# A change to a kernel

A Trainium2 kernel in raw Bass. Each change is traced through the code before it is run; then its result is given, and at the end why.

## The inputs

From the reference program:

~~~python
kernel_name = 'mk_xattn_ffn_d1_seqx_r8_8334b7'
~~~

The reference program's inputs, by name, type and shape:

~~~text
x: float32 [32, 56, 128]
ctx_1024: float32 [32, 1500, 128]
mask_Bx1xSxS2_ik1: int32 [32, 1, 56, 1500]
L0_xattn_Wq: float32 [128, 128]
L0_xattn_bq: float32 [128]
L0_xattn_Wk: float32 [128, 128]
L0_xattn_bk: float32 [128]
L0_xattn_Wv: float32 [128, 128]
L0_xattn_bv: float32 [128]
L0_xattn_Wo: float32 [128, 128]
L0_xattn_bo: float32 [128]
L0_ffn_w1: float32 [512, 128]
L0_ffn_w2: float32 [128, 512]
~~~

## The kernel

This version passes the check below. Parts that the changes do not touch are left out, as marked.

~~~python
from contextlib import ExitStack
import concourse.bass as bass
from concourse import mybir
F32 = mybir.dt.float32
F32R = mybir.dt.float32r
BF16 = mybir.dt.bfloat16
I32 = mybir.dt.int32
ALU = mybir.AluOpType
ACT = mybir.ActivationFunctionType
AX = mybir.AxisListType
B, SQ, D = 32, 56, 128
SK = 1500
H = 16
HD = D // H
FF = 4 * D
KC = 125
NC = SK // KC
SEG = 4 * KC
NSEG = SK // SEG
# ... lines 20 to 44 stand in the diff
        kind = word.rstrip("0123456789")
# ... lines 46 to 59 stand in the diff
    out = []
    for slot in base:
        if AHEAD.get(slot[0], 0) in ahead and slot[0] not in OF_PAIR and slot[0] not in ("rows", "hid"):
            out.append(slot)
        out += at.get(slot, [])
# ... lines 65 to 78 stand in the diff
    "last_odd": ahead_only(ODD, (-1, 0)),
    "tail": order("own D O rows0 rows1 H G hid0 hid1 hid2 hid3 U Y"),
}
PREVIOUS = {"lead": "open", "first_even": "lead", "first_odd": "first_even", "even": "odd", "odd": "even",
            "last_even": "odd", "last_odd": "last_even", "tail": "last_odd"}
# ... lines 84 to 90 stand in the diff
    return bank
BANK = {how: banks(FLAT[how]) for how in PASS}
def uses(how, bank):
    return sum(b == bank for b in BANK[how].values())
def fills_before(how, i, bank):
    first = sum(uses(h, bank) for h in ("open", "lead", "first_even", "first_odd"))
    body = uses("even", bank) + uses("odd", bank)
    if how in ("even", "odd"):
        return first + (i - 1) * body + (uses("even", bank) if how == "odd" else 0)
    order = ["open", "lead", "first_even", "first_odd", None, "last_even", "last_odd", "tail"]
    return sum((B // 2 - 2) * body if h is None else uses(h, bank) for h in order[:order.index(how)])
def before(how, slot):
    bank, at = BANK[how][slot], FLAT[how].index(slot)
# ... lines 104 to 110 left out
def xattn_ffn(nc, x, ctx_in, mask, wq, bq, wk, bk, wv, bv, wo, bo, w1, w2, out):
    es = ExitStack()
    with es:
        def sb(name, shape, dt=F32):
            return es.enter_context(nc.sbuf_tensor(name, shape, dt))
        def sem(name):
            return es.enter_context(nc.semaphore(name))
        ident = sb("ident", [128, 128])
        ident_bf = sb("ident_bf", [128, 128], BF16)
# ... lines 120 to 127 stand in the diff
        bv_sb = sb("bv_sb", [D, 1])
        wo_sb = sb("wo_sb", [D, D])
# ... lines 130 to 143 left out
        wtern_bf = sb("wtern_bf", [128, 2, FF], BF16)
        x_rows = sb("x_rows", [PAIR, NT, D])
# ... lines 146 to 173 stand in the diff
        attn = sb("attn", [128, 2, 2, SQ])
        row_n = sb("row_n", [PAIR, 1, D])
# ... lines 176 to 184 left out
        ps_s = es.enter_context(nc.psum_tensor("ps_s", [128, NS, 512], F32))
        ps_v = es.enter_context(nc.psum_tensor("ps_v", [128, 512], F32))
        ps_p = es.enter_context(nc.psum_tensor("ps_p", [128, NBANK, 512], F32))
        x_loaded = [sem("x_loaded0"), sem("x_loaded_rest")]
        wq_loaded = sem("wq_loaded")
# ... lines 190 to 193 left out
        ff_loaded = sem("ff_loaded")
        ctx_loaded = [sem("ctx_loaded0"), sem("ctx_loaded1")]
# ... lines 196 to 201 stand in the diff
        k_hi_ready = sem("k_hi_ready")
        k_lo_ready = sem("k_lo_ready")
        vals_ready = sem("vals_ready")
        mask_biased = sem("mask_biased")
        mask_summed = sem("mask_summed")
        some_found = sem("some_found")
# ... lines 208 to 216 stand in the diff
        shift_placed = [sem("shift_placed0"), sem("shift_placed1")]
        scores_ready = sem("scores_ready")
        exp_done = sem("exp_done")
        pv_done = sem("pv_done")
# ... lines 221 to 230 left out
        xn_copied = sem("xn_copied")
        q_copied = sem("q_copied")
# ... lines 233 to 246 left out
        out_ready = sem("out_ready")
        stored = sem("stored")
        def batch(i, off=0):
            return 2 * i + off, i + off // 2, off % 2
        def later(bt, n):
            b, k, p = bt
            return b + n, k + (p + n) // 2, (p + n) % 2
        def wait(e, semaphore, value):
            if not isinstance(value, int) or value > 0:
                e.wait_ge(semaphore, value)
        ctx_flat = ctx_in.rearrange("b k d -> (b k d)")
        mask_flat = mask.rearrange("b a q k -> (b a q k)")
# ... lines 259 to 272 left out
        def wait_bank_free(e, slot, how, st):
            last, ago = before(how, slot)
            if last is not None:
                e.wait_ge(left_bank[last[0]], number(last, later(st, -ago)))
        def wait_bank_full(e, slot, how, st):
            k = BANK[how][slot]
            turn = FLAT[how][:FLAT[how].index(slot) + 1]
            e.wait_ge(bank_full[k], fills_before(how, st[1], k) + sum(BANK[how][s] == k for s in turn))
        def steps(e, step):
            step(batch(0, 0), "first_even")
            step(batch(0, 1), "first_odd")
            with e.Fori(1, B // 2 - 1) as i:
                step(batch(i, 0), "even")
                step(batch(i, 1), "odd")
            step(batch(B // 2 - 1, 0), "last_even")
            step(batch(B // 2 - 1, 1), "last_odd")
# ... lines 289 to 325 stand in the diff
                if not isinstance(t, int):
                    at, added = sp.snap(at), sp.snap(added)
                sp.wait_ge(out_ready, added)
                src = x_flat[:, bass.ds(t * D if isinstance(t, int) else sp.snap(t * D), D)]
                sp.dma_start(out_flat[bass.ds(at, rows)].rearrange("(r d) -> r d", d=D), src).then_inc(stored, 16)
            def step(bt):
                b, k, p = bt
                loop = not isinstance(b, int)
                if loop or b + 3 < B:
                    load(later(bt, 3))
                if p == 1 and (loop or b > 1):
# ... lines 337 to 351 stand in the diff
            sp.dma_start(wv_sb[:], wv).then_inc(wv_loaded, 16)
            sp.dma_start(w1_sb[:], w1.rearrange("(a p) i -> p a i", p=128)).then_inc(ff_loaded, 16)
            sp.dma_start(w2_sb[:], w2).then_inc(ff_loaded, 16)
# ... lines 355 to 361 stand in the diff
                for g in range(4):
# ... lines 363 to 369 stand in the diff
                step(batch(i, 0))
                step(batch(i, 1))
            for off in range(4):
# ... lines 373 to 379 stand in the diff
        def _(pool):
            made = 0
            def put(ins):
                nonlocal made
                made += 1
                ins.then_inc(zeroed, 1)
                pool.wait_ge(zeroed, made)
            put(pool.memset(ident[:], 0.0))
            put(pool.affine_select(out=ident[:], in_=ident[:], compare_op=ALU.not_equal, fill=1.0,
                                   base=0, pattern=[[-1, 128]], channel_multiplier=1))
            put(pool.tensor_copy(ident_bf[:], ident[:]))
# ... lines 391 to 396 stand in the diff
                for base, mult in ((0, 1), (HD - 1, -1)):
                    put(pool.affine_select(out=part, in_=part, compare_op=ALU.is_ge, fill=0.0, base=base,
                                           pattern=[[-HD * mult, HH], [0, SQ]], channel_multiplier=mult))
            put(pool.memset(every_eight[:], 1.0))
            for base, mult in ((0, 1), (HD - 1, -1)):
                put(pool.affine_select(out=every_eight[:], in_=every_eight[:], compare_op=ALU.is_ge, fill=0.0,
                                       base=base, pattern=[[-HD * mult, 2 * HD]], channel_multiplier=mult))
            for a in range(2):
# ... lines 405 to 421 stand in the diff
                def put_q(ins):
# ... lines 423 to 447 stand in the diff
            pool.wait_ge(xn_ready, NGRP)
            pool.wait_ge(bo_folded, 1)
            bo_b = bo_sb[:].rearrange("p (a d) -> p a d", a=1).to_broadcast([PAIR, NT, D])
            pool.tensor_tensor(x_rows[:], x_rows[:], bo_b, ALU.add).then_inc(bo_added, 1)
# ... lines 452 to 457 left out
        def _(act):
            act.dma_start(ctx_sb[:, 0], ctx_flat[0:SK * D].rearrange("(c k d) -> k c d", k=KC, d=D))\
# ... lines 460 to 473 stand in the diff
                if kind not in "TKVXG":
                    return
                bank = ps_p[:, BANK[how][slot], :]
                wait_bank_full(act, slot, how, st)
                if kind == "T":
                    act.activation(ctx_t[:, p, n * SEG:(n + 1) * SEG], bank[:, 0:SEG], ACT.Copy)\
# ... lines 480 to 499 stand in the diff
                b, k, p = bt
# ... lines 501 to 507 stand in the diff
                act.activation(wtern[:, 0, :], w1_sb[:].rearrange("p a i -> p (a i)"), ACT.Abs,
                               accum_out=wsum[:, 0:1]).then_inc(wsum_ready, 1)
                act.activation(wtern[:, 1, :], w2_sb[:], ACT.Abs, accum_out=wsum[:, 1:2]).then_inc(wsum_ready, 1)
            def step(bt, how):
# ... lines 512 to 518 stand in the diff
                        sum_weights()
                    elif kind in BANKED:
# ... lines 521 to 527 left out
        def _(pe):
            pe.wait_ge(consts, 1)
            def fill(slot, how, st):
                kind, n = slot
                b, k, p = later(st, AHEAD.get(kind, 0))
                t = pair_of(st)
                bank = ps_p[:, BANK[how][slot], :]
# ... lines 535 to 541 stand in the diff
                if kind == "W":
                    pe.wait_ge(wtern_ready, n + 1)
                if kind == "V" and n == 0 and how == "lead":
# ... lines 545 to 565 left out
                if kind == "K":
                    pe.wait_ge(ctx_t_ready, NSEG * b + n + 1)
# ... lines 568 to 579 stand in the diff
                if kind == "T":
                    for c in range(4):
                        mm = pe.transpose(bank[:, c * KC:(c + 1) * KC], ctx_sb[:, p, 4 * n + c, :],
                                          ident[0:KC, 0:KC])
                elif kind == "K":
                    mm = pe.matmul(bank[:, 0:SEG], wk_sb[:], ctx_t[:, p, n * SEG:(n + 1) * SEG], start=True, stop=True)
                elif kind == "V":
                    for c in range(4):
                        at = (4 * n + c) * KC
# ... lines 589 to 617 stand in the diff
                    for a in range(4):
                        mm = pe.transpose(bank.bitcast(BF16)[:, a * D:(a + 1) * D],
                                          wtern_bf[:, n, a * D:(a + 1) * D], ident_bf[:])
                elif kind == "O":
                    for half in range(2):
                        mm = pe.matmul(bank[0:PAIR, 0:D], attn[:, half].rearrange("p b q -> p (b q)"),
                                       wo_rows[:, half, :], start=(half == 0), stop=(half == 1))
                elif kind == "D":
                    mm = pe.matmul(bank[:, 0:2 * SQ], den_of_row[:], pv_own[:].rearrange("p t q -> p (t q)"),
# ... lines 627 to 629 left out
                elif kind == "H":
                    mm = pe.transpose(bank.bitcast(BF16)[:, 0:PAIR], row_q[:], ident_bf[0:PAIR, 0:PAIR])
                elif kind == "G":
                    mm = pe.matmul(bank[0:PAIR, :], row_t[:], w1t[:], start=True, stop=True)
                elif kind == "U":
                    for a in range(FF // D):
                        mm = pe.transpose(bank.bitcast(BF16)[:, a * PAIR:(a + 1) * PAIR],
                                          hid_q[:, a * D:(a + 1) * D], ident_bf[0:PAIR, 0:PAIR])
                else:
                    for a in range(FF // D):
# ... lines 640 to 674 stand in the diff
                    wait(pe, pv_taken, b)
                pe.wait_ge(vals_ready, NSEG * b + n + 1)
                pe.wait_ge(exp_done, 2 * (NC * b + NG * (n + 1)))
                for c in range(NG * n, NG * (n + 1)):
# ... lines 679 to 692 stand in the diff
                        close_score(bt, n)
                    elif kind == "P":
# ... lines 695 to 702 left out
        def _(dve):
            def chain(semaphore, passed):
                count = 0
                def link(*linked):
                    nonlocal count
                    for ins in linked:
                        ins.then_inc(semaphore, 1)
# ... lines 710 to 727 left out
            def norm_group(g):
                dve.wait_ge(x_loaded[min(g, 1)], 16)
                if g > 1:
                    dve.wait_ge(xn_copied, g - 1)
# ... lines 732 to 735 left out
                ins.then_inc(xn_ready, 1)
# ... lines 737 to 761 left out
            def quantise_hidden(st, part):
# ... lines 763 to 767 left out
                def link(ins):
                    nonlocal hid_done
                    hid_done += 1
                    ins.then_inc(hid_step, 1)
# ... lines 772 to 778 left out
                elif part == 2:
                    dve.tensor_scalar(hid_stat[:, 4:5], hid_stat[:, 1:2], wscale[0:PAIR, 1:2], 1.0 / 127.0,
                                      ALU.mult, ALU.mult)
# ... lines 782 to 802 stand in the diff
                b, k, p = later(st, AHEAD.get(kind, 0))
                t = pair_of(st)
# ... lines 805 to 837 stand in the diff
                        .then_inc(wsum_taken, 1)
                    dve.wait_ge(wsum_taken, 1)
# ... lines 840 to 845 left out
                elif kind == "W":
                    wait_bank_full(dve, slot, how, st)
                    dst = (w1t[:], w2t[:].rearrange("p a o -> p (a o)"))[n]
                    dve.tensor_scalar(dst, bank.bitcast(BF16)[:, 0:FF], -1.0, None, ALU.max).then_inc(wt_copied, 1)
                elif kind == "D":
                    if p == 0:
                        wait(dve, x1_ready, k)
                    wait_bank_full(dve, slot, how, st)
                    dve.reciprocal(recip[:].rearrange("p t q -> p (t q)"), bank[:, 0:2 * SQ]).then_inc(norm_step, 1)
                    dve.wait_ge(norm_step, b + 1)
                    dve.tensor_tensor(attn[:, :, p, :], pv_own[:], recip[:], ALU.mult).then_inc(attn_ready, 1)
                elif kind == "B":
                    wait_bank_full(dve, slot, how, st)
                    dve.tensor_tensor(bo_sb[:], bank[0:PAIR, 0:D], bo_sb[:], ALU.add).then_inc(bo_folded, 1)
                elif kind == "O":
# ... lines 861 to 866 left out
                    dve.tensor_tensor(rows, bank[0:PAIR, 0:D], rows, ALU.add).then_inc(x1_ready, 1)
# ... lines 868 to 875 left out
                elif kind == "Y":
                    wait_bank_full(dve, slot, how, st)
                    if not isinstance(t, int):
                        rows = x_flat[:, bass.ds(t * D, D)]
                    else:
                        rows = x_rows[:, t, :]
                    dve.scalar_tensor_tensor(out=rows, in0=bank[0:PAIR, 0:D], scalar=hid_stat[:, 4:5], in1=rows,
                                             op0=ALU.mult, op1=ALU.add).then_inc(out_ready, 1)
# ... lines 884 to 890 stand in the diff
                dve.wait_ge(pv_done, NSEG * (b + 1))
                wait(dve, attn_ready, b)
                dve.tensor_scalar(pv_own[:], half[0], own_half[:, 0:1], None, ALU.mult).then_inc(pv_half, 1)
                dve.wait_ge(pv_half, b + 1)
                dve.scalar_tensor_tensor(out=pv_own[:], in0=half[1], scalar=own_half[:, 1:2], in1=pv_own[:],
                                         op0=ALU.mult, op1=ALU.add).then_inc(pv_taken, 1)
            def step(st, how):
                for slot in PASS[how]:
                    kind, n = slot
                    if kind == "own":
                        own_values(later(st, -1))
                    elif kind == "some":
                        find_some(later(st, 2))
# ... lines 904 to 910 stand in the diff
                        quantise_hidden(st, n)
                    elif kind == "norm":
                        norm_group(n)
# ... lines 914 to 920 stand in the diff
            step(batch(-1, 0), "open")
            step(batch(-1, 1), "lead")
            dve.wait_ge(wo_loaded, 16 * N_WO)
            dve.tensor_scalar(wo_bv[:], wo_sb[:], bv_sb[:, 0:1], None, ALU.mult).then_inc(wo_scaled, 1)
# ... lines 925 to 944 left out
    for i, (shape, dtype) in enumerate(_OUTS):
# ... lines 946 to 951 left out
~~~

## The check

Each version is built for the chip and then run in the instruction-level simulator with its race detector on. The run must end, and the outputs must be finite and agree with the reference within bounds. A version can fail by a data race, a semaphore race, a deadlock, NaN or inf, wrong values, a read of memory that it has not written, or a refusal by the build. The simulator fills memory that was never written with NaN and refuses most reads of bytes that still belong to an earlier tile. The race detector takes semaphore waits and drains, with what follows from them, as order. Queue order serves between TensorE's matmuls and transposes, except in the row-tile case below; on another engine it does not order a compute instruction's write after an earlier compute instruction's read, whatever the distance. It also counts as data races, when nothing orders them, two engines on one PSUM bank and 32-partition quadrant, reads included; two matmuls from different row tiles of one tiling mode into one bank and quadrant; and two Pool instructions in which different Q7 cores both read or both write the same 16 partitions, the cores being counted from each operand's start partition. A wait on an engine's compute instruction covers its earlier compute instructions. Most reads of SBUF or PSUM bytes last written under another tensor's name are refused, padding included.

## Change 1, to the kernel above

~~~diff
--- before.py
+++ after.py
@@ -20,25 +20,27 @@
 HH = H // 2
 HC = HH * SQ
 HR = HH * HD
-ONE = HR + SQ
 PAIR = 2 * SQ
-NBLK = H * SQ // 128
-MID = NBLK // 2
+SLOT = 64
+NPAIR = H // 2
+MROWS = SLOT + SQ
+NM = NPAIR * NSEG
 NV = H // 2
 VT = 4 * HD
 VH = 2 * HD
 NT = B * SQ // PAIR
+NGRP = 4
 BIG = float(2 ** 30)
+LOWEST = -3.0e38
 MAGIC = 1.5 * 2 ** 23
 EPS = 1e-5
 RSQRT_BITS = float(0x5F3759DF)
 AHEAD = {"T": 2, "K": 2, "F": 2, "V": 1, "M": 1, "R": 1, "D": -1,
          "k": 2, "sum": 2, "some": 2, "bias": 2, "neg": 1, "own": -1}
-NGRP = 4
 OF_PAIR = "OHGUY"
 BANKED = "TKFVMRDOHGUYXQZWB"
 TAKEN_BY_DVE = "kFMRQZWDBOHUY"
-COUNT = {"T": 3, "K": 3, "F": 1, "V": 3, "M": 21, "R": 1, "D": 1}
+COUNT = {"T": 3, "K": 3, "F": 1, "V": 3, "M": NM, "R": 1, "D": 1}
 def order(text):
     tokens = []
     for word in text.split():
@@ -46,14 +48,14 @@
         tokens.append((kind, int(word[len(kind):] or 0)))
     return tokens
 EVEN = order("""
-    own T0 s0 s1 s2 D0 f0 T1 f1 f2 M0 S3 M1 M2 S4 M3 M4 S5 S6 S7 M5 S8 sum M6 S9 M7 M8 O0 rows S10
-    T2 M9 S11 k0 K0 S12 M10 S13 P0 M11 S14 M12 S15 M13 M14 S16 some P1 M15 M16 M17 M18 S17 F0 S18 K1
-    M19 S19 S20 k1 M20 neg V0 K2 R0 S21 S22 k2 bias S23 V1 V2 rows1 P2
+    own s0 T0 T1 D0 f0 M0 M1 M2 M3 S1 V0 O0 S2 T2 M4 M5 M6 M7 S3 rows S4 K0 k0 M8 M9 M10 M11 S5 V1 bias0
+    P0 S6 sum some F0 M12 M13 M14 M15 S7 V2 S8 K1 k1 rows1 M16 M17 M18 M19 S9 P1 bias1 S10 M20 M21 M22 M23
+    S11 neg K2 k2 R0 bias2 P2
 """)
 ODD = order("""
-    s0 s1 own s2 T0 T1 f0 f1 M0 f2 M1 M2 M3 S3 H0 S4 S5 M4 S6 S7 M5 sum M6 M7 S8 S9 M8 T2 M9 K0 G0
-    S10 k0 M10 M11 P0 hid M12 hid1 S11 D0 S12 K1 M13 k1 S13 S14 M14 K2 hid2 S15 S16 hid3 M15 S17 S18
-    S19 k2 U0 M16 S20 S21 M17 S22 M18 M19 M20 neg P1 Y0 R0 S23 some bias V0 F0 V1 P2 V2
+    own s0 T0 T1 D0 f0 M0 M1 M2 M3 S1 V0 H0 S2 T2 M4 M5 M6 M7 S3 G0 S4 K0 k0 M8 M9 M10 M11 S5 V1 bias0 hid
+    P0 S6 sum some F0 hid1 M12 M13 M14 M15 S7 V2 hid2 S8 K1 k1 hid3 M16 M17 M18 M19 S9 P1 U0 bias1 S10 M20 M21 M22 M23
+    S11 neg K2 k2 R0 Y0 bias2 P2
 """)
 def with_more(base, more, ahead=(-1, 0, 1, 2)):
     at = {order(word)[0]: order(text) for word, text in more.items()}
@@ -65,14 +67,14 @@
     return out
 def ahead_only(base, ahead):
     return [slot for slot in base if AHEAD.get(slot[0], 0) in ahead]
-LEAD = "T0 T1 T2 " + " ".join(f"M{n}" for n in range(21)) + """ neg R sum some F K0 k0 K1 k1 K2 k2
-    V0 V1 V2 bias"""
+LEAD = "T0 T1 T2 " + " ".join(f"M{n}" for n in range(NM)) + """ neg R sum some F K0 k0 K1 k1 K2 k2
+    V0 V1 V2 bias0 bias1 bias2"""
 PASS = {
-    "open": order("T0 T1 T2 X0 Q0 Q1 sum some F K0 k0 K1 k1 K2 k2 bias"),
+    "open": order("T0 T1 T2 X0 Q0 K0 k0 K1 k1 K2 k2 sum some F bias0 bias1 bias2"),
     "lead": order(LEAD),
-    "first_even": with_more(EVEN, {"s1": "norm1", "S5": "X1 norm2", "S7": "Q2", "S9": "Q3 abs", "S11": "B", "k1": "X2", "S21": "Q4", "S23": "Q5",
-                             "M20": "Z"}, ahead=(0, 1, 2)),
-    "first_odd": with_more(ODD, {"s1": "norm3", "S5": "W0", "S7": "W1", "S11": "X3", "k1": "Q6", "S21": "Q7"}),
+    "first_even": with_more(EVEN, {"S1": "norm1", "S2": "X1 norm2", "S3": "Q1", "S4": "abs", "S5": "B", "K1": "X2", "S10": "Q2",
+                             "M23": "Z"}, ahead=(0, 1, 2)),
+    "first_odd": with_more(ODD, {"S1": "norm3", "S2": "W0", "S3": "W1", "S5": "X3", "K1": "Q3"}),
     "even": EVEN,
     "odd": ODD,
     "last_even": ahead_only(EVEN, (-1, 0, 1)),
@@ -84,7 +86,7 @@
 NBANK = 4
 NS = 3
 NG = 4
-NP = 6
+NP = NC
 FLAT = {how: [s for s in PASS[how] if s[0] in BANKED] for how in PASS}
 def banks(slots):
     bank = {s: (n - len(slots)) % NBANK for n, s in enumerate(slots)}
@@ -120,8 +122,8 @@
         ones_bf = sb("ones_bf", [128, 128], BF16)
         ones_f = sb("ones_f", [128, 128])
         head_of_row = sb("head_of_row", [128, HH, SQ])
-        wq_sb = sb("wq_sb", [D, 2, 2, HR])
-        bq_sb = sb("bq_sb", [D, 2])
+        wq_sb = sb("wq_sb", [D, D])
+        bq_sb = sb("bq_sb", [D, 1])
         wk_sb = sb("wk_sb", [D, D])
         bk_sb = sb("bk_sb", [D, 1])
         wv_sb = sb("wv_sb", [D, D])
@@ -146,28 +148,28 @@
         xn = sb("xn", [PAIR, 2, 4, D])
         xn_stat = sb("xn_stat", [PAIR, 12, 4])
         xnt = sb("xnt", [D, 2, 4 * PAIR])
-        q_dup = sb("q_dup", [128, 2, B * SQ])
+        q_all = sb("q_all", [D, B * SQ])
         ctx_sb = sb("ctx_sb", [KC, 2, NC, D])
         mask_sb = sb("mask_sb", [128, 2, SK], I32)
         ctx_t = sb("ctx_t", [D, 2, SK])
-        k_hi = sb("k_hi", [D, SK], F32R)
-        k_lo = sb("k_lo", [D, SK], F32R)
-        keys1 = sb("keys1", [128, 2, 2, SK], F32R)
-        keys2 = sb("keys2", [128, 2, 2, SK], F32R)
-        vals = sb("vals", [KC, NC, NV, 2, VH])
-        qry1 = sb("qry1", [128, 2, 2, HC], F32R)
-        qry2 = sb("qry2", [128, 2, 2, HC], F32R)
+        k_hi = sb("k_hi", [D, 2, SK], F32R)
+        k_lo = sb("k_lo", [D, 2, SK], F32R)
+        mask_bias = sb("mask_bias", [128, 2, SK], F32R)
+        vals = sb("vals", [KC, 2, NC, NV, 2, VH])
+        qry_hi = sb("qry_hi", [D, 2, HH, SLOT], F32R)
+        qry_lo = sb("qry_lo", [D, 2, HH, SQ], F32R)
+        own_query = sb("own_query", [128, 2, HH, SQ], F32R)
         mask_sum_junk = sb("mask_sum_junk", [128, SK], BF16)
         mask_sum = sb("mask_sum", [128, 1])
         some_key = sb("some_key", [128, 1])
         some_diag = sb("some_diag", [128, SQ], BF16)
-        q_flag = sb("q_flag", [128, 2, SQ])
-        q_hi = sb("q_hi", [HR, 2, SQ], F32R)
-        q_lohi = sb("q_lohi", [128, 2, SQ], F32R)
-        seg_max = sb("seg_max", [128, NBLK, NSEG])
-        neg_max = sb("neg_max", [128, NBLK])
-        qry_mid = sb("qry_mid", [128, 2, 2, 128], F32R)
-        shift = sb("shift", [NBLK, 128], F32R)
+        q_flag = sb("q_flag", [D, SQ])
+        q_hi = sb("q_hi", [D, SQ], F32R)
+        q_lo = sb("q_lo", [D, SQ], F32R)
+        max_junk = sb("max_junk", [128, NBANK, SEG], BF16)
+        seg_max = sb("seg_max", [128, NPAIR, NSEG])
+        neg_max = sb("neg_max", [128, NPAIR])
+        shift = sb("shift", [NPAIR, 2, SLOT], F32R)
         probs = sb("probs", [KC, NP, 2, HC])
         pv_own = sb("pv_own", [128, 2, SQ])
         recip = sb("recip", [128, 2, SQ])
@@ -196,6 +198,7 @@
         mask_loaded = [sem("mask_loaded0"), sem("mask_loaded1")]
         zeroed = sem("zeroed")
         consts = sem("consts")
+        mask_edge = sem("mask_edge")
         filled = sem("filled")
         bank_full = [sem(f"bank_full{k}") for k in range(NBANK)]
         ctx_t_ready = sem("ctx_t_ready")
@@ -208,9 +211,7 @@
         some_diag_ready = sem("some_diag_ready")
         q_flag_ready = sem("q_flag_ready")
         q_step = sem("q_step")
-        keys1_placed = [[sem(f"keys1_placed{p}_half{h}") for h in range(2)] for p in range(2)]
-        keys2_hi_placed = [sem("keys2_hi_placed0"), sem("keys2_hi_placed1")]
-        keys2_lo_placed = [sem("keys2_lo_placed0"), sem("keys2_lo_placed1")]
+        seg_begun = sem("seg_begun")
         seg_done = sem("seg_done")
         neg_max_ready = sem("neg_max_ready")
         shift_ready = sem("shift_ready")
@@ -289,37 +290,29 @@
         block = es.enter_context(nc.Block())
         @block.sync
         def _(sp):
-            def copy(dst, src):
-                return sp.dma_start(dst.bitcast(F32), src.bitcast(F32))
+            def load_mask(dst_b, p):
+                src = mask_flat[bass.ds(dst_b, SQ * SK)].rearrange("(q k) -> q k", k=SK)
+                for at in (0, SLOT):
+                    sp.dma_start(mask_sb[at:at + SQ, p, :], src).then_inc(mask_loaded[p], 16)
             def load(bt):
                 b, k, p = bt
                 at_ctx, at_mask = b * (SK * D), b * (SQ * SK)
-                turned, biased = NSEG * (b - 1), b - 1
+                turned, biased = NSEG * (b - 1), NSEG * (b - 1)
                 if not isinstance(b, int):
                     at_ctx, at_mask = sp.snap(at_ctx), sp.snap(at_mask)
-                    turned, biased = sp.snap(turned), sp.snap(biased)
+                    turned = biased = sp.snap(turned)
                 wait(sp, ctx_t_ready, turned)
                 src = ctx_flat[bass.ds(at_ctx, SK * D)].rearrange("(c k d) -> k c d", k=KC, d=D)
                 sp.dma_start(ctx_sb[:, p], src).then_inc(ctx_loaded[p], 16)
                 wait(sp, mask_biased, biased)
-                src = mask_flat[bass.ds(at_mask, SQ * SK)].rearrange("(q k) -> q k", k=SK)
-                sp.dma_start(mask_sb[HR:ONE, p, :], src).then_inc(mask_loaded[p], 16)
-            def place_keys(bt):
-                b, k, p = bt
-                sp.wait_ge(k_lo_ready, NSEG * (b + 1))
-                wait(sp, scores_ready, 2 * NC * b - 2 * NC)
+                load_mask(at_mask, p)
+            def place_shift(bt):
+                b, k, p = bt
+                sp.wait_ge(shift_ready, b + 1)
                 for h in range(2):
-                    copy(keys1[0:HR, p, h, :], k_hi[HR * h:HR * (h + 1), :]).then_inc(keys1_placed[p][h], 16)
-                sp.wait_ge(mask_biased, b + 1)
-                copy(keys1[HR:ONE, p, 1, :], keys1[HR:ONE, p, 0, :]).then_inc(keys1_placed[p][1], 16)
-                for h in range(2):
-                    copy(keys2[0:HR, p, h, :], k_hi[HR * h:HR * (h + 1), :]).then_inc(keys2_hi_placed[p], 16)
-                for h in range(2):
-                    copy(keys2[HR:128, p, h, :], k_lo[HR * h:HR * (h + 1), :]).then_inc(keys2_lo_placed[p], 16)
-            def place_shift(bt):
-                b, k, p = bt
-                sp.wait_ge(shift_ready, b + 1)
-                sp.dma_start(qry1[ONE:ONE + 1, p, :, :].bitcast(F32), shift[:].bitcast(F32)).then_inc(shift_placed[p], 16)
+                    row = SLOT * h + SQ
+                    sp.dma_start(own_query[row:row + 1, p, :, :].bitcast(F32),
+                                 shift[4 * h:4 * (h + 1), :, 0:SQ].bitcast(F32)).then_inc(shift_placed[p], 16)
             def store(bt):
                 t, rows = pair_of(bt), PAIR * D
                 at, added = t * rows, t + 1
@@ -337,15 +330,12 @@
                     store(bt)
                 if loop or b + 1 < B:
                     place_shift(later(bt, 1))
-                if loop or b + 2 < B:
-                    place_keys(later(bt, 2))
             x_groups = x_v.rearrange("t p d -> p t d")
             sp.dma_start(x_rows[:, 0:4], x_groups[:, 0:4]).then_inc(x_loaded[0], 16)
-            for d in range(2):
-                sp.dma_start(wq_sb[:, :, d, :], wq.rearrange("k (h n) -> k h n", h=2)).then_inc(wq_loaded, 16)
-                for h in range(2):
-                    sp.dma_start(bq_sb[HR * d:HR * (d + 1), h:h + 1],
-                                 bq[HR * h:HR * (h + 1)].rearrange("(p a) -> p a", a=1)).then_inc(wq_loaded, 16)
+            sp.dma_start(wq_sb[:], wq).then_inc(wq_loaded, 16)
+            sp.dma_start(bq_sb[:], bq.rearrange("(p a) -> p a", a=1)).then_inc(wq_loaded, 16)
+            sp.wait_ge(mask_edge, 2)
+            load_mask(0, 0)
             sp.wait_ge(ctx_loaded[0], 16)
             load(batch(0, 1))
             sp.dma_start(x_rows[:, 4:NT], x_groups[:, 4:NT]).then_inc(x_loaded[1], 16)
@@ -355,7 +345,6 @@
             sp.dma_start(wo_sb[:], wo).then_inc(wo_loaded, 16)
             sp.dma_start(bv_sb[:], bv.rearrange("(p a) -> p a", a=1)).then_inc(wo_loaded, 16)
             sp.dma_start(bo_sb[:], bo.rearrange("(a d) -> a d", a=1).to_broadcast([PAIR, D])).then_inc(wo_loaded, 16)
-            place_keys(batch(0, 0))
             load(batch(0, 2))
             sp.wait_ge(halves_known, 1)
             for t in range(2):
@@ -363,7 +352,6 @@
                     at = VH * (4 * t + g)
                     sp.dma_start(wo_rows[VT * g:VT * g + VH, t, :], wo[at:at + VH, :]).then_inc(wo_rows_loaded, 16)
             place_shift(batch(0, 0))
-            place_keys(batch(0, 1))
             step(batch(0, 0))
             step(batch(0, 1))
             with sp.Fori(1, B // 2 - 2) as i:
@@ -373,7 +361,7 @@
                 step(batch(B // 2 - 2, off))
             store(batch(B // 2, 1))
             sp.wait_ge(stored, 16 * NT)
-        N_WQ = 6
+        N_WQ = 2
         N_WO = 3
         N_WO_ROWS = 8
         @block.gpsimd
@@ -391,6 +379,9 @@
             put(pool.memset(ones_f[:], 1.0))
             pool.tensor_copy(ones_bf[:], ones_f[:]).then_inc(consts, 1)
             pool.wait_ge(consts, 1)
+            for n, at in enumerate((32, 96)):
+                pool.memset(mask_sb[at:at + 32, :, :], 0).then_inc(mask_edge, 1)
+                pool.wait_ge(mask_edge, n + 1)
             put(pool.memset(head_of_row[:], 1.0))
             for d in range(2):
                 part = head_of_row[HR * d:HR * (d + 1)]
@@ -405,17 +396,12 @@
                 put(pool.tensor_copy(den_of_row[:].rearrange("p (g a r) -> p g a r", g=4, a=2)[:, :, a, :],
                                      ident[:].rearrange("p (g a r) -> p g a r", g=4, a=2)[:, :, 1, :]))
             pool.memset(wo_rows[:], 0.0).then_inc(halves_known, 1)
-            put(pool.memset(qry_mid[:].bitcast(F32), 0.0))
-            for p in range(2):
-                for h in range(2):
-                    src = ident[HR:ONE, HR:ONE].rearrange("p (a q) -> p a q", a=1).to_broadcast([SQ, HH, SQ])
-                    put(pool.tensor_copy(qry1[HR:ONE, p, h, :].rearrange("p (a q) -> p a q", a=HH), src))
-                for h in range(2):
-                    ins = pool.memset(keys1[96:128, p, h, :].bitcast(F32), 1.0)
-                    if h == 0:
-                        put(ins)
-                ins.then_inc(filled, 1)
-                pool.wait_ge(filled, p + 1)
+            put(pool.memset(qry_hi[:].bitcast(F32), 0.0))
+            for at in (0, SLOT):
+                src = ident[at:at + SQ, at:at + SQ].rearrange("p (a q) -> p a q", a=1).to_broadcast([SQ, HH, SQ])
+                for p in range(2):
+                    pool.tensor_copy(own_query[at:at + SQ, p, :, :], src).then_inc(filled, 1)
+                    pool.wait_ge(filled, 2 * (at // SLOT) + p + 1)
             def q_blocks(bt):
                 b, k, p = bt
                 n = 0
@@ -423,25 +409,15 @@
                     nonlocal n
                     n += 1
                     ins.then_inc(q_step, 1)
-                    pool.wait_ge(q_step, 12 * b + n)
+                    pool.wait_ge(q_step, 4 * b + n)
                 def heads_of(ap):
-                    return ap.bitcast(F32).rearrange("p (a q) -> p a q", a=1).to_broadcast([ap.shape[0], HH, SQ])
+                    return ap.bitcast(F32).rearrange("p (a q) -> p a q", a=1).to_broadcast([D, HH, SQ])
                 pool.wait_ge(q_flag_ready, b + 1)
-                for h in range(2):
-                    for dst, at in ((q_hi, slice(0, HR)), (q_lohi, slice(HR, 128))):
-                        put_q(pool.tensor_tensor(dst[at, h, :], q_flag[at, h, :], ones_f[at, 0:SQ], ALU.mult))
-                    put_q(pool.tensor_tensor(q_lohi[0:HR, h, :], q_flag[0:HR, h, :], q_hi[:, h, :].bitcast(F32),
-                                             ALU.subtract))
-                wait(pool, scores_ready, 2 * NC * (b - 1))
-                for h in range(2):
-                    put_q(pool.tensor_tensor(qry1[0:HR, p, h, :].rearrange("p (a q) -> p a q", a=HH),
-                                             head_of_row[0:HR], heads_of(q_hi[:, h, :]), ALU.mult))
-                    cols = slice(128 * MID, HC) if h == 0 else slice(0, 128 * (MID + 1) - HC)
-                    put_q(pool.tensor_tensor(qry_mid[0:ONE, p, h, 64 * h:64 * (h + 1)],
-                                             qry1[0:ONE, p, h, cols].bitcast(F32), ones_f[0:ONE, 0:64], ALU.mult))
-                for h in range(2):
-                    put_q(pool.tensor_tensor(qry2[:, p, h, :].rearrange("p (a q) -> p a q", a=HH),
-                                             head_of_row[:], heads_of(q_lohi[:, h, :]), ALU.mult))
+                put_q(pool.tensor_tensor(q_hi[:], q_flag[:], ones_f[:, 0:SQ], ALU.mult))
+                put_q(pool.tensor_tensor(q_lo[:], q_flag[:], q_hi[:].bitcast(F32), ALU.subtract))
+                wait(pool, scores_ready, NC * (b - 1))
+                put_q(pool.tensor_tensor(qry_hi[:, p, :, 0:SQ], head_of_row[:], heads_of(q_hi[:]), ALU.mult))
+                put_q(pool.tensor_tensor(qry_lo[:, p, :, :], head_of_row[:], heads_of(q_lo[:]), ALU.mult))
             q_blocks(batch(0, 0))
             q_blocks(batch(0, 1))
             q_blocks(batch(0, 2))
@@ -460,14 +436,12 @@
                 .then_inc(ctx_loaded[0], 16)
             act.dma_start(wk_sb[:], wk).then_inc(wk_loaded, 16)
             act.dma_start(bk_sb[:], bk.rearrange("(p a) -> p a", a=1)).then_inc(wk_loaded, 16)
-            act.dma_start(mask_sb[HR:ONE, 0, :], mask_flat[0:SQ * SK].rearrange("(q k) -> q k", k=SK))\
-                .then_inc(mask_loaded[0], 16)
             def sum_mask(bt):
                 b, k, p = bt
-                act.wait_ge(mask_loaded[p], 16 * (k + 1))
+                act.wait_ge(mask_loaded[p], 32 * (k + 1))
                 wait(act, some_found, b)
-                act.activation(mask_sum_junk[HR:ONE, :], mask_sb[HR:ONE, p, :], ACT.Abs,
-                               accum_out=mask_sum[HR:ONE, :]).then_inc(mask_summed, 1)
+                act.activation(mask_sum_junk[0:SQ, :], mask_sb[0:SQ, p, :], ACT.Abs,
+                               accum_out=mask_sum[0:SQ, :]).then_inc(mask_summed, 1)
             def take(slot, how, st):
                 kind, n = slot
                 b, k, p = later(st, AHEAD.get(kind, 0))
@@ -480,20 +454,17 @@
                         .then_inc(ctx_t_ready, 1)
                 elif kind == "X":
                     if n >= 2:
-                        act.wait_ge(q_copied, 2 * n - 2)
+                        act.wait_ge(q_copied, n - 1)
                     act.activation(xnt[:, n % 2, :], bank[:, 0:4 * PAIR], ACT.Copy).then_inc(xn_copied, 1)
                 elif kind == "G":
                     act.activation(gelu, bank[0:PAIR, :], ACT.Gelu, scale=row_stat[:, 13:14]).then_inc(gelu_done, 1)
                 elif kind == "K":
-                    if n == 0:
-                        wait(act, keys1_placed[1 - p][0], 16 * (k + p))
-                        wait(act, keys1_placed[1 - p][1], 32 * (k + p))
-                        wait(act, keys2_hi_placed[1 - p], 32 * (k + p))
-                    act.activation(k_hi[:, n * SEG:(n + 1) * SEG], bank[:, 0:SEG], ACT.Identity,
+                    wait(act, scores_ready, NC * (b - 2) + NG * (n + 1))
+                    act.activation(k_hi[:, p, n * SEG:(n + 1) * SEG], bank[:, 0:SEG], ACT.Identity,
                                    bias=bk_sb[:, 0:1]).then_inc(k_hi_ready, 1)
                 else:
-                    wait(act, pv_done, NSEG * (b - 1) + n + 1)
-                    act.activation(vals[:, 4 * n:4 * n + 4, :, 0, :].rearrange("p c v r -> p (c v) r"),
+                    wait(act, pv_done, NSEG * (b - 2) + n + 1)
+                    act.activation(vals[:, p, 4 * n:4 * n + 4, :, 0, :].rearrange("p c v r -> p (c v) r"),
                                    bank[0:KC, :].rearrange("p (v r) -> p v r", r=VH), ACT.Copy)\
                         .then_inc(vals_ready, 1)
             def exp(bt, j):
@@ -501,7 +472,7 @@
                 c, h = divmod(j, 2)
                 if h == 0:
                     wait(act, pv_done, NSEG * b + (c - NP) // NG + 1)
-                act.wait_ge(scores_ready, 2 * NC * b + j + 1)
+                act.wait_ge(scores_ready, NC * b + c + 1)
                 act.activation(probs[:, c % NP, h], ps_s[0:KC, j % NS, 0:HC], ACT.Exp).then_inc(exp_done, 1)
             def sum_weights():
                 act.wait_ge(ff_loaded, 32)
@@ -512,7 +483,8 @@
                 for slot in PASS[how]:
                     kind, n = slot
                     if kind in ("S", "f"):
-                        exp(bt, n)
+                        exp(bt, 2 * n)
+                        exp(bt, 2 * n + 1)
                     elif kind == "sum":
                         sum_mask(later(bt, 2))
                     elif kind == "abs":
@@ -535,7 +507,7 @@
                 if kind == "X":
                     pe.wait_ge(xn_ready, n + 1)
                 if kind == "Q":
-                    pe.wait_ge(xn_copied, n // 2 + 1)
+                    pe.wait_ge(xn_copied, n + 1)
                     pe.wait_ge(wq_loaded, 16 * N_WQ)
                 if kind == "Z":
                     pe.wait_ge(wsum_ready, 2)
@@ -568,12 +540,9 @@
                 if kind == "F":
                     pe.wait_ge(some_diag_ready, b + 1)
                 if kind == "M" and n == 0:
-                    pe.wait_ge(mask_biased, b + 1)
-                    pe.wait_ge(keys1_placed[p][0], 16 * (k + 1))
-                    pe.wait_ge(q_step, 12 * b + 7)
-                if kind == "M" and n == MID * NSEG:
-                    pe.wait_ge(keys1_placed[p][1], 32 * (k + 1))
-                    pe.wait_ge(q_step, 12 * b + 10)
+                    pe.wait_ge(q_step, 4 * b + 3)
+                if kind == "M" and n % NPAIR == 0:
+                    pe.wait_ge(k_hi_ready, NSEG * b + n // NPAIR + 1)
                 if kind == "R":
                     pe.wait_ge(neg_max_ready, b + 1)
                 wait_bank_free(pe, slot, how, st)
@@ -589,29 +558,21 @@
                         mm = pe.matmul(bank[0:KC, c * D:(c + 1) * D], ctx_t[:, p, at:at + KC], wv_sb[:],
                                        start=True, stop=True)
                 elif kind == "F":
-                    mm = pe.matmul(bank[:, 0:SQ], ones_bf[HR:ONE, :], some_diag[HR:ONE, :], start=True, stop=True)
+                    mm = pe.matmul(bank[:, 0:SQ], ones_bf[0:SQ, :], some_diag[0:SQ, :], start=True, stop=True)
                 elif kind == "M":
-                    m, s = divmod(n, NSEG)
-                    at = slice(s * SEG, (s + 1) * SEG)
-                    if m == MID:
-                        mm = pe.matmul(bank[:, 0:SEG], qry_mid[0:ONE, p, 0, :], keys1[0:ONE, p, 0, at],
-                                       start=True, stop=False)
-                        mm = pe.matmul(bank[:, 0:SEG], qry_mid[0:ONE, p, 1, :], keys1[0:ONE, p, 1, at],
-                                       start=False, stop=True)
-                    else:
-                        h = m // (MID + 1)
-                        cols = slice(128 * m - HC * h, 128 * (m + 1) - HC * h)
-                        mm = pe.matmul(bank[:, 0:SEG], qry1[0:ONE, p, h, cols], keys1[0:ONE, p, h, at],
-                                       start=True, stop=True)
+                    s, j = divmod(n, NPAIR)
+                    r, g = divmod(j, 4)
+                    rows, a = slice(32 * g, 32 * (g + 1)), 4 * (g % 2) + 2 * r
+                    mm = pe.matmul(bank[0:MROWS, 0:SEG],
+                                   qry_hi[rows, p, a:a + 2, :].rearrange("p a q -> p (a q)")[:, 0:MROWS],
+                                   k_hi[rows, p, s * SEG:(s + 1) * SEG], start=True, stop=True)
                 elif kind == "R":
-                    mm = pe.transpose(bank[0:NBLK, 0:128], neg_max[:], ident[:])
+                    mm = pe.transpose(bank[0:NPAIR, 0:MROWS], neg_max[0:MROWS, :], ident[0:MROWS, 0:MROWS])
                 elif kind == "X":
                     for r in range(4):
                         mm = pe.transpose(bank[:, r * PAIR:(r + 1) * PAIR], xn[:, n % 2, r, :], ident[0:PAIR, 0:PAIR])
                 elif kind == "Q":
-                    g, h = divmod(n, 2)
-                    mm = pe.matmul(bank[:, 0:4 * PAIR], wq_sb[:, h].rearrange("p a n -> p (a n)"),
-                                   xnt[:, g % 2, :], start=True, stop=True)
+                    mm = pe.matmul(bank[:, 0:4 * PAIR], wq_sb[:], xnt[:, n % 2, :], start=True, stop=True)
                 elif kind == "Z":
                     mm = pe.matmul(bank[:, 0:2], ones_f[:], wsum[:], start=True, stop=True)
                 elif kind == "W":
@@ -640,35 +601,37 @@
                         mm = pe.matmul(bank[0:PAIR, 0:D], hid_t[:, a, :], w2t[:, a, :],
                                        start=(a == 0), stop=(a == FF // D - 1))
                 mm.then_inc(bank_full[BANK[how][slot]], 1)
-            def first_pass(bt, c, h, start):
-                b, k, p = bt
-                return pe.matmul(ps_s[0:KC, (2 * c + h) % NS, 0:HC], keys1[0:ONE + 1, p, h, c * KC:(c + 1) * KC],
-                                 qry1[0:ONE + 1, p, h, :], start=start, stop=not start)
-            def second_pass(bt, c, h, start):
-                b, k, p = bt
-                return pe.matmul(ps_s[0:KC, (2 * c + h) % NS, 0:HC], keys2[:, p, h, c * KC:(c + 1) * KC],
-                                 qry2[:, p, h, :], start=start, stop=not start)
-            def score(bt, j):
-                b, k, p = bt
-                c, h = divmod(j, 2)
-                wait(pe, exp_done, 2 * NC * b + j - NS + 1)
-                first_pass(bt, c, h, True)
-                second_pass(bt, c, h, False).then_inc(scores_ready, 1)
-            def open_score(bt, j):
-                b, k, p = bt
-                c, h = divmod(j, 2)
-                if j == 0:
-                    pe.wait_ge(keys2_hi_placed[p], 32 * (k + 1))
-                    pe.wait_ge(keys2_lo_placed[p], 32 * (k + 1))
-                    pe.wait_ge(q_step, 12 * (b + 1))
-                wait(pe, exp_done, 2 * NC * b + j - NS + 1)
-                second_pass(bt, c, h, True)
-            def close_score(bt, j):
-                b, k, p = bt
-                c, h = divmod(j, 2)
-                if j == 0:
-                    pe.wait_ge(shift_placed[p], 16 * (k + 1))
-                first_pass(bt, c, h, False).then_inc(scores_ready, 1)
+            def score(bt, c, first, last):
+                b, k, p = bt
+                at = slice(c * KC, (c + 1) * KC)
+                hi, lo, bias = k_hi[:, p, at], k_lo[:, p, at], mask_bias[:, p, at]
+                q_hi_of, q_lo_of = qry_hi[:, p, :, 0:SQ], qry_lo[:, p, :, :]
+                products = [(hi, q_hi_of, HR), (lo, q_hi_of, HR), (hi, q_lo_of, HR),
+                            (bias, own_query[:, p, :, :], SQ + 1)]
+                for n in range(first, last):
+                    key, query, rows = products[n]
+                    for h in range(2):
+                        part = slice(SLOT * h, SLOT * h + rows)
+                        mm = pe.matmul(ps_s[0:KC, (2 * c + h) % NS, 0:HC].rearrange("k (a q) -> k a q", a=HH),
+                                       key[part, :], query[part], start=(n == 0), stop=(n == 3))
+                return mm
+            def open_score(bt, c):
+                b, k, p = bt
+                if c == 0:
+                    pe.wait_ge(q_step, 4 * (b + 1))
+                if c % NG == 0:
+                    pe.wait_ge(k_lo_ready, NSEG * b + c // NG + 1)
+                wait(pe, exp_done, 2 * (NC * b + c) - 1)
+                score(bt, c, 0, 3)
+            def close_score(bt, c):
+                b, k, p = bt
+                if c == 0:
+                    pe.wait_ge(shift_placed[p], 32 * (k + 1))
+                if c == 0 and isinstance(b, int) and b < 2:
+                    pe.wait_ge(filled, 4)
+                if c % NG == 0:
+                    pe.wait_ge(mask_biased, NSEG * b + c // NG + 1)
+                score(bt, c, 3, 4).then_inc(scores_ready, 1)
             def values(bt, n):
                 b, k, p = bt
                 if n == 0:
@@ -679,14 +642,15 @@
                     for t in range(NV):
                         r, col = 32 * (t % 4), PAIR * (t // 4)
                         src = probs[:, c % NP].rearrange("p h n -> p (h n)")[:, t * PAIR:(t + 1) * PAIR]
-                        mm = pe.matmul(ps_v[r:r + VT, col:col + PAIR], vals[:, c, t].rearrange("p a r -> p (a r)"), src,
+                        mm = pe.matmul(ps_v[r:r + VT, col:col + PAIR], vals[:, p, c, t].rearrange("p a r -> p (a r)"), src,
                                        start=(c == 0 and t < 4), stop=(c == NC - 1), skip_group_check=True)
                 mm.then_inc(pv_done, 1)
             def step(bt, how):
                 for slot in PASS[how]:
                     kind, n = slot
                     if kind == "S":
-                        score(bt, n)
+                        open_score(bt, n)
+                        close_score(bt, n)
                     elif kind == "s":
                         open_score(bt, n)
                     elif kind == "f":
@@ -782,21 +746,23 @@
                     link(dve.tensor_scalar(hid_scaled, gelu, hid_stat[:, 3:4], MAGIC, ALU.mult, ALU.add))
                 else:
                     dve.tensor_scalar(hid_q[:], hid_scaled, MAGIC, None, ALU.subtract).then_inc(hid_q_ready, 1)
-            def bias_mask(bt):
-                b, k, p = bt
-                dve.wait_ge(mask_loaded[p], 16 * (k + 1))
-                if isinstance(b, int) and b < 2:
-                    dve.wait_ge(filled, b + 1)
-                wait(dve, scores_ready, 2 * NC * (b - 1))
-                dve.tensor_scalar(keys1[HR:ONE, p, 0, :], mask_sb[HR:ONE, p, :], 0.0, -BIG,
+            def bias_mask(bt, n):
+                b, k, p = bt
+                at = slice(n * SEG, (n + 1) * SEG)
+                if n == 0:
+                    dve.wait_ge(mask_loaded[p], 32 * (k + 1))
+                    if isinstance(b, int) and b < 2:
+                        dve.wait_ge(mask_edge, 2)
+                wait(dve, scores_ready, NC * (b - 2) + NG * (n + 1))
+                dve.tensor_scalar(mask_bias[0:MROWS + 1, p, at], mask_sb[0:MROWS + 1, p, at], 0.0, -BIG,
                                   ALU.is_equal, ALU.mult).then_inc(mask_biased, 1)
             def find_some(bt):
                 b, k, p = bt
                 dve.wait_ge(mask_summed, b + 1)
-                dve.tensor_scalar(some_key[HR:ONE, :], mask_sum[HR:ONE, :], 0.5, None, ALU.is_gt)\
+                dve.tensor_scalar(some_key[0:SQ, :], mask_sum[0:SQ, :], 0.5, None, ALU.is_gt)\
                     .then_inc(some_found, 1)
                 dve.wait_ge(some_found, b + 1)
-                dve.tensor_scalar(some_diag[HR:ONE, :], ident[HR:ONE, HR:ONE], some_key[HR:ONE, 0:1], None, ALU.mult)\
+                dve.tensor_scalar(some_diag[0:SQ, :], ident[0:SQ, 0:SQ], some_key[0:SQ, 0:1], None, ALU.mult)\
                     .then_inc(some_diag_ready, 1)
             def take(slot, how, st):
                 kind, n = slot
@@ -805,33 +771,35 @@
                 bank = ps_p[:, BANK[how]["K" if kind == "k" else kind, n], :]
                 if kind == "k":
                     dve.wait_ge(k_hi_ready, NSEG * b + n + 1)
-                    if n == 0:
-                        wait(dve, keys2_lo_placed[1 - p], 32 * (k + p))
                     at = slice(n * SEG, (n + 1) * SEG)
-                    dve.scalar_tensor_tensor(out=k_lo[:, at], in0=bank[:, 0:SEG], scalar=bk_sb[:, 0:1],
-                                             in1=k_hi[:, at].bitcast(F32), op0=ALU.add, op1=ALU.subtract)\
+                    dve.scalar_tensor_tensor(out=k_lo[:, p, at], in0=bank[:, 0:SEG], scalar=bk_sb[:, 0:1],
+                                             in1=k_hi[:, p, at].bitcast(F32), op0=ALU.add, op1=ALU.subtract)\
                         .then_inc(k_lo_ready, 1)
                 elif kind == "F":
                     wait_bank_full(dve, slot, how, st)
-                    wait(dve, q_step, 12 * b - 6)
-                    for h in range(2):
-                        ins = dve.tensor_tensor(q_flag[:, h, :], q_dup[:, h, bass.ds(b * SQ, SQ)], bank[:, 0:SQ],
-                                                ALU.mult)
-                    ins.then_inc(q_flag_ready, 1)
+                    wait(dve, q_step, 4 * b - 2)
+                    dve.tensor_tensor(q_flag[:], q_all[:, bass.ds(b * SQ, SQ)], bank[:, 0:SQ], ALU.mult)\
+                        .then_inc(q_flag_ready, 1)
                 elif kind == "M":
-                    m, s = divmod(n, NSEG)
-                    wait_bank_full(dve, slot, how, st)
-                    dve.tensor_reduce(seg_max[:, m, s:s + 1], bank[:, 0:SEG], AX.X, ALU.max)\
+                    s, j = divmod(n, NPAIR)
+                    r, g = divmod(j, 4)
+                    if j == 0:
+                        dve.wait_ge(mask_biased, NSEG * b + s + 1)
+                    wait_bank_full(dve, slot, how, st)
+                    dve.sem_inc(seg_begun, 1)
+                    dve.tensor_tensor_reduce(max_junk[0:MROWS, BANK[how][slot], :], bank[0:MROWS, 0:SEG],
+                                             mask_bias[0:MROWS, p, s * SEG:(s + 1) * SEG].bitcast(F32), 1.0, LOWEST,
+                                             ALU.add, ALU.max, seg_max[0:MROWS, 2 * g + r, s:s + 1])\
                         .then_inc(seg_done, 1)
                 elif kind == "R":
                     wait_bank_full(dve, slot, how, st)
-                    wait(dve, shift_placed[1 - p], 16 * (k + p))
-                    dve.tensor_copy(shift[:], bank[0:NBLK, 0:128]).then_inc(shift_ready, 1)
+                    wait(dve, shift_placed[1 - p], 32 * (k + p))
+                    dve.tensor_scalar(shift[:].rearrange("j s q -> j (s q)")[:, 0:MROWS], bank[0:NPAIR, 0:MROWS],
+                                      -1.0 / BIG, None, ALU.mult).then_inc(shift_ready, 1)
                 elif kind == "Q":
-                    g, h = divmod(n, 2)
-                    wait_bank_full(dve, slot, how, st)
-                    dve.tensor_scalar(q_dup[:, h, g * 4 * PAIR:(g + 1) * 4 * PAIR], bank[:, 0:4 * PAIR],
-                                      bq_sb[:, h:h + 1], float(HD) ** -0.5, ALU.add, ALU.mult).then_inc(q_copied, 1)
+                    wait_bank_full(dve, slot, how, st)
+                    dve.tensor_scalar(q_all[:, n * 4 * PAIR:(n + 1) * 4 * PAIR], bank[:, 0:4 * PAIR],
+                                      bq_sb[:, 0:1], float(HD) ** -0.5, ALU.add, ALU.mult).then_inc(q_copied, 1)
                 elif kind == "Z":
                     wait_bank_full(dve, slot, how, st)
                     dve.tensor_scalar(wscale[:], bank[:, 0:2], 1.0 / (D * FF), EPS, ALU.mult, ALU.max)\
@@ -884,7 +852,8 @@
             def turn_max(bt):
                 b, k, p = bt
                 dve.wait_ge(seg_done, COUNT["M"] * (b + 1))
-                dve.tensor_reduce(neg_max[:], seg_max[:], AX.X, ALU.max, negate=True).then_inc(neg_max_ready, 1)
+                dve.tensor_reduce(neg_max[0:MROWS], seg_max[0:MROWS], AX.X, ALU.max, negate=True)\
+                    .then_inc(neg_max_ready, 1)
             def own_values(bt):
                 b, k, p = bt
                 half = [ps_v[:, 0:2 * PAIR].rearrange("p (t j q) -> p t j q", t=2, j=2)[:, :, j, :] for j in range(2)]
@@ -904,7 +873,7 @@
                     elif kind == "neg":
                         turn_max(later(st, 1))
                     elif kind == "bias":
-                        bias_mask(later(st, 2))
+                        bias_mask(later(st, 2), n)
                     elif kind == "rows":
                         quantise_rows(st, n)
                     elif kind == "hid":
@@ -914,7 +883,8 @@
                     elif kind in TAKEN_BY_DVE:
                         take(slot, how, st)
             norm_group(0)
-            dve.memset(vals[:].rearrange("k c v a r -> k (c v) a r")[:, :, 1, :], 1.0)
+            for p in range(2):
+                dve.memset(vals[:, p].rearrange("k c v a r -> k (c v) a r")[:, :, 1, :], 1.0)
             dve.wait_ge(wq_loaded, 16 * N_WQ)
             dve.wait_ge(wk_loaded, 32)
             dve.wait_ge(consts, 1)
~~~

### Trace

1. The diff, hunk by hunk.
- Constants: SLOT=64, NPAIR=8, MROWS=120, NM=24, NP=12, COUNT["M"]=24.
- Pass orders: EVEN, ODD, LEAD, open and the `with_more` insertions are rewritten. `S` now means one key chunk with both halves, and `bias` comes in three parts.
- SBUF: `keys1`, `keys2`, `qry1`, `qry2`, `qry_mid` go. `k_hi`, `k_lo`, `vals` are doubled, and `mask_bias`, `qry_hi`, `qry_lo`, `own_query`, `max_junk` arrive.
- Semaphores: the key placement ones go, `mask_edge` and `seg_begun` arrive.
- SP: two mask copies, two shift rows, no key copies.
- Pool: edge memsets, identity rows, four `q_step` per batch.
- ACT: segment waits on `scores_ready` and `pv_done`.
- PE: M uses 32-row operands, scores use 64-row operands.
- DVE: bias by segment, max through `tensor_tensor_reduce`, scaled shift.

2. Space. Old changed buffers: keys 48000, queries 14336, `k_hi`/`k_lo` 12000, `vals` 12288, `q_dup` 14336, `probs` 21504, the rest about 5000, so about 127500 bytes per partition. New: 12000·3 + 24576 + 4096+3584+3584 + 7168 + 43008 + 4000 + about 1800 = about 127800. There is almost no growth.

3. Head indexing. M n=13 gives s=1, j=5, r=1, g=1: rows 32..63, a=4+2=6. Rows 32..63 hold local heads 4..7, so heads 6 and 7 are right, and the block is 2g+r=3, heads 6 and 7. For g=3, r=1: rows 96..127, a=6, block 7, heads 14 and 15. The stationary slice is 120 wide and takes gap columns 56..63. `put(pool.memset(qry_hi[:].bitcast(F32), 0.0))` writes them, and later writes touch only `0:SQ`.

4. Edge rows of the mask. `mask_sb[32:64]` and `[96:128]` are zeroed, and `sp.wait_ge(mask_edge, 2)` precedes `load_mask(0, 0)`. The loads cover 0..55 and 64..119. `mask_bias[0:MROWS + 1]` reads 0..120, all written. Rows 56 and 120 are zero, so their bias is -BIG. Times the shift, which is -1/BIG times the negated maximum, this gives the negated maximum. A fully masked query has q_flag 0, maximum -BIG, shift -1, and its sum is -BIG+BIG=0: finite and uniform.

5. Shift rows. `shift[4*h:4*(h+1), :, 0:SQ]` is 4·2·56=448 elements for a destination of 8·56=448. Head order 2j+s agrees. The old copy also paired differently shaped sides of equal size. The DVE wait `32 * (k + p)` counts two DMAs per batch: b=1 wants 32 on slot 0, b=2 wants 32 on slot 1. Row 56 of `own_query` is overwritten for b+2 only after R(b+2), whose PE fill follows the scores of b.

6. Do score matmuls from different row tiles meet in one bank? Half h uses rows 64h, with 64 or 57 rows, so all four products of a half stay in one row tile. Halves go to banks 2c%3 and (2c+1)%3. Bank reuse is j after j-3, the other half. For j=2c+1 the earlier tenant is 2c-2, which needs exp_done 24b+2c-1; the code waits `2 * (NC * b + c) - 1`. For j=2c the need is lower. 24b is a multiple of 3, so batches join cleanly. This closes the bank conflict.

7. M row tiles. M0..M3 use four row groups in successive banks. Each refill passes `wait_bank_free`, for M on `seg_done` (24 per batch, n rising). The Trainium skill's PSUM page warns of row tiles sharing a bank; here the semaphore separates them. Row starts 0/32/64/96 are the ones its TensorE page names.

8. `max_junk` is indexed by bank. A second write to a slot follows a `bank_full` wait whose fill waited for the earlier `seg_done`, so it is ordered. `seg_max` is read in `turn_max` after `seg_done` 24(b+1). Its next writes come after DVE takes R, whose fill waited on `neg_max_ready`. `tensor_tensor_reduce` has one PSUM and one SBUF input, a legal pair. Its argument order cannot be checked from the printed lines. `seg_begun` has no waiter, so it cannot race with a wait.

9. Key overwrite. In pass st, K is for batch st+2 in the slot the scores of st read. ACT waits `NC * (b - 2) + NG * (n + 1)`: 12st+4, 8, 12. K0 stands after S4, K1 after S8, K2 after S11, so the counts 5, 9, 12 are already issued. `k` waits `k_hi_ready`, hence inherits it. The M reads of that slot are in pass st-1.

10. Mask bias overwrite. bias0 follows S5, bias1 follows S9, bias2 follows S11, against 4, 8, 12. Could the next mask load overtake ACT's `sum_mask`, now that bias0 precedes `sum`? Load b waits for `mask_biased` 3(b-1), hence for bias2, and bias2 follows `some`, which waited for `mask_summed`. Closed.

11. `probs` and `vals`. With NP=12, exp c=0 waits pv_done 3b-2, c=4 waits 3b-1, c=8 waits 3b: exactly the earlier batch's group. ACT's V for batch st+1 waits 3(st-1)+n+1, the values last reading that slot. P0 follows S5 and needs chunks 0..3. P2 ends the pass.

12. Queries. q_step counts 4b+1..4b+4. F waits 4b-2, both readers of `q_flag` for b-1. M waits 4b+3 (`qry_hi`), scores 4(b+1). Pool waits scores_ready 12(b-1) before overwriting slot p. M0 of pass 1 needs q_blocks(2), which needs the scores of pass 0, issued before it on PE. No cycle. `filled` reaches 4 through waits of 1, 2, 3, 4, and close_score waits for 4.

13. SP cycle? Step b loads b+3 (needs bias of b+1, pass b-1), stores (Y0 in pass b), then places shift b+1 (R0 in pass b). f0 of pass b+1 needs that. T0 of pass b+1 needs the load. All point backwards. At start, load(2) needs open's T and bias only.

14. Q groups. Four groups of 448 columns fill 1792. X2 wants q_copied 1, X3 wants 2; Q1 stands after S3 of first_even, before both. In open, the banked order T0 T1 T2 X0 Q0 K0 K1 K2 F puts F four turns after Q0, so its fill follows q_copied. Group 1 is first needed by batch 8. The bodies of `number` and `before` are left out; the counts above fit their visible use.

15. Weighing. No fault was found. The riskiest new access is the two-half score into three rotating banks from different row tiles, closed by `wait(pe, exp_done, 2 * (NC * b + c) - 1)`. Next is the in-pass overwrite of `k_hi` and `mask_bias`, closed by the segment waits on `scores_ready`. What remains is builder acceptance of the reduce call and the small-row float32r operands. The forecast is that it passes.

Verdict before the run: it passes the check (chance of passing: 77 in 100).

### Result

The version failed with a data race.

~~~text
PsumBankConflict: PSUM bank conflict (core 0): PE WRITE(ps_p) and the earlier DVE READ(ps_p) both use PSUM bank 7, partitions 0-31, and nothing orders them: the earlier instruction is DVE instruction #302 and engine PE is only synchronized with DVE instructions through #300.
Prior Instruction I-3888 : DVE TensorScalarPtr wait:S[shift_placed1]>=32 out=[dt.float32r@shift_set:[[128, 8], [1, 120]]] in=[dt.float32@ps_p_set+1536:[[2048, 8], [1, 120]], -0.0000000009313225746154785] op0=AluOpType.mult reverse0=False op1=AluOpType.bypass reverse1=False apply_transpose=False is_tensor_scalar_addr=False is_scalar_tensor_tensor=False is_tensor_tensor_scan=False negate_second_output=False  update:S[shift_ready]++1
Current Instruction I-1860 :  PE Matmult wait:S[out_ready]>=R[PE_tmp_1857] out=[dt.float32@ps_p_set+1536:[[2048, 128], [1, 125]]] in=[dt.float32@ident_set:[[128, 125], [1, 125]], dt.float32@ctx_sb_set:[[3072, 125], [1, 128]]] start_tensor_calc=True stop_tensor_calc=True is_transpose=True tile_size=(128, 128) tile_position=(0, 0) 
~~~

## Trying a fix

DVE instruction #302 is R0 of batch 2, in `first_odd`; its read of `ps_p` bank index 3 is unordered before PE's T transpose opening `even`. Banks count back from a pass's end. `with_more` drops Y0 from `first_odd`, so R0 is last, in bank 3. `odd` now ends K2, R0, Y0, putting Y0 there. `PREVIOUS` names `odd` for every `even`, so T0 waits for Y0's `out_ready`, even on the first loop turn, which follows `first_odd`; that count does not cover R0. The new ODD tail set it off; the old one ended R0 V0 F0 V1 V2 in both passes. A repair must give both passes the same last four banked slots. Moving Y0 before M20 gives M22 M23 K2 R0 in both, without changing the shared loop code.

~~~diff
--- before.py
+++ after.py
@@ -55,6 +55,6 @@
 ODD = order("""
     own s0 T0 T1 D0 f0 M0 M1 M2 M3 S1 V0 H0 S2 T2 M4 M5 M6 M7 S3 G0 S4 K0 k0 M8 M9 M10 M11 S5 V1 bias0 hid
-    P0 S6 sum some F0 hid1 M12 M13 M14 M15 S7 V2 hid2 S8 K1 k1 hid3 M16 M17 M18 M19 S9 P1 U0 bias1 S10 M20 M21 M22 M23
-    S11 neg K2 k2 R0 Y0 bias2 P2
+    P0 S6 sum some F0 hid1 M12 M13 M14 M15 S7 V2 hid2 S8 K1 k1 hid3 M16 M17 M18 M19 S9 P1 U0 bias1 S10 Y0 M20 M21 M22 M23
+    S11 neg K2 k2 R0 bias2 P2
 """)
 def with_more(base, more, ahead=(-1, 0, 1, 2)):
~~~

`even` T0 now waits on R0's `shift_ready`, and the other three banks carry M22, M23 and K2 after both passes. Pass lengths stay 37 and 40, so fill totals and space do not change. Y0 still follows U0 in DVE and PE order, and bias1 needs only chunk 7, so no cycle appears. The risk is a left-out wait around `hid_stat` or `hid_t`, or a second fault later in the loop that the first one hid. Chance of passing: 82 in 100.

The patched version passed the check.

The run confirms that the new tail removes the reported race and that no further fault shows in the check; the patched version was not run on a chip. The patch cures the fault by making the tenants named at the loop's entry the real ones. It gives up Y0's place behind M20 to M23, K2 and R0. Y0 directly before M22 would give the same last four. Equal last four slots are one repair and not, as the try said, a must: it is enough that each wait at the loop's entry covers the real last tenant of its bank, which a wait for R0's `shift_ready` on PE before the loop would also have done for bank 3. That T0 now waits on `shift_ready` rests on the left-out `left_bank`.

## Why change 1 failed

The deciding rule comes from the Trainium skill's PSUM page and from the check: a TensorE write and a VectorE read of one bank and quadrant must be ordered. A wait gives that order only if, on every path into the loop body, it covers the bank's real last tenant. Before the change, equal banked tails protected the entry. A chip could raise `PSUM_COLLISION` or read wrong maxima; the timing there is not run.

The trace in hindsight. Step 14 went wrong. It closed with "The bodies of `number` and `before` are left out; the counts above fit their visible use", after checking banks only in `open`. It assumed that `wait_bank_free` names the real tenant at every pass boundary. Step 7 leaned on the same: "Each refill passes `wait_bank_free`". Listing the last four banked slots of `odd` (M23 K2 R0 Y0) beside those of `first_odd` (M22 M23 K2 R0) would have shown it, since `with_more`, `banks` and PREVIOUS are printed. In banks 0 to 2 the expected tenants come later on DVE than the real ones, so only the wait for bank 3 was exposed.

Step 1 noted that the orders were rewritten, and no later step compared the banked slots at their ends. Step 15's "No fault was found" falls with this. The trace named no second fault, and the patched version showed none.

To carry over. When slot orders change and banks are counted from a list's end, compare the last NBANK banked slots of every list that can precede a loop body, the peeled first pass included. Where they differ, check that each wait still covers the real tenant. A wait naming a tenant that the peeled pass lacks may be met at once.
